# A change to a kernel

A Trainium2 kernel in raw Bass. Each change is traced through the code before it is run; then its result is given, and at the end why.

## The inputs

From the reference program:

~~~python
kernel_name = 'mk_sandwich_d1_jaxref_r8_6a6fe5'
~~~

The reference program's inputs, by name, type and shape:

~~~text
L0_attn_x: float32 [4, 512, 128]
L0_attn_w_qkv: float32 [384, 128]
L0_attn_w_out: float32 [128, 128]
L0_ffn_router_w: float32 [128, 8]
L0_ffn_w1: float32 [8, 128, 128]
L0_ffn_w2: float32 [8, 128, 128]
L0_ffn_shared_gate_up: float32 [128, 256]
L0_ffn_shared_down: float32 [128, 128]
L0_ffn_shared_gate_w: float32 [128, 1]
~~~

## The kernel

This version passes the check below. Parts that the changes do not touch are left out, as marked.

~~~python
import math
from contextlib import ExitStack
import concourse.bass as bass
from concourse import mybir
F32 = mybir.dt.float32
F32R = mybir.dt.float32r
U32 = mybir.dt.uint32
ACT = mybir.ActivationFunctionType
ALU = mybir.AluOpType
AX = mybir.AxisListType
P = 128
B, T, D = 4, 512, 128
NT = T // P
HT = NT // 2
TH = T // 2
H, HD = 16, 8
G = 4
HG = H // G
KEYS = 64
KB = NT * KEYS
KH = KB // 2
PARTS = 3
SNAKE = 23
E = 8
RC = E + 2
VW = 32
QSCALE = float(HD) ** -0.5
EPS = 1e-5
ADDED = 4
TANH = 4
MROW = 96
C_ID = 0
C_HM = C_ID + P
C_ONE = C_HM + HG
C_VM = C_ONE + G * HG
C_IO = C_VM + 2
C_END = C_IO + E
def hidden_bank(n):
    if n == E + 4:
        return 1
    return 4 + n % 2 if n < E + 2 else (2, 4, 3)[(n - E - 2) % 3]
def output_bank(m, tile=0):
    if m == (E + 1) * B - 1 and tile >= HT:
        return 0
    return (3, 0)[m % 2] if m < E + 1 else 5 + (m - E - 1) % 3
def scalar_k(b, k):
    return k in ((-1, 1, 3) if b == B - 1 else (-1, 1, 3, 5))
def weighted(m, tiles=NT):
    b, k = m // (E + 1), m % (E + 1) - 1
    mine = [(c, j) for c in range(B) for j in range(-1, E) if scalar_k(c, j) == scalar_k(b, k)]
    return "yb" if scalar_k(b, k) else "ya", NT * mine.index((b, k)) + tiles
def made(b, k):
    if b == 0:
        return ("sh0", k + 2) if k < TANH else ("sh", k - TANH + 1)
    return "sh", E - TANH + (E + 1) * (b - 1) + k + 2
def program(nc, x, w_qkvT, w_outT, router_w, w1, w2, gate_up, down, gate_w, xp, consts, out):
    with ExitStack() as ctx:
        def sb(name, shape, dt=F32):
            return ctx.enter_context(nc.sbuf_tensor(name, shape, dt))
        def sem(name):
            return ctx.enter_context(nc.semaphore(name))
        cst = sb("cst", [P, C_END])
        sel = sb("sel", [P, G, 8, 32], F32R)
        X = sb("X", [P, B, NT, D])
        XP = sb("XP", [P, B, NT, D])
        XN = sb("XN", [P, 2, NT, D])
        xT = sb("xT", [P, T])
# ... lines 68 to 73 left out
        xk = sb("xk", [P, NT, P])
        Qs = sb("Qs", [P, 2, G, T], F32R)
        Ks = sb("Ks", [P, G, KB], F32R)
        Kb = sb("Kb", [P, 2, G, NT, HG, KEYS], F32R)
        Vb = sb("Vb", [P, 2, NT, H // 2, VW])
        AVs = sb("AVs", [P, 2, 2 * P])
        kone = sb("kone", [P, G, HG, KEYS], F32R)
        negm = sb("negm", [P, 2, NT, H])
        Mq = sb("Mq", [P, 2, NT, P], F32R)
        Pr = sb("Pr", [P, 4, 4, P])
        rden = sb("rden", [P, 2, 2, H, 2])
        Y = sb("Y", [P, NT, D])
        O = sb("O", [P, 2, NT, D])
        oT = sb("oT", [P, T])
        TR = sb("TR", [P, B, NT, D])
        X3 = sb("X3", [P, NT, D])
        XH = sb("XH", [P, B, T], F32R)
        XL = sb("XL", [P, B, T], F32R)
# ... lines 92 to 107 left out
        FO = XN
        LG = sb("LG", [P, B, NT, RC])
        DL = sb("DL", [P, B, NT, E + 1])
        EX = sb("EX", [P, B, NT, E + 1])
        EZ = sb("EZ", [P, B, NT])
        PB = sb("PB", [P, B, NT, E])
        M8 = sb("M8", [P, B, NT, 8])
        I8 = sb("I8", [P, B, NT, 8], U32)
        EQ = sb("EQ", [P, B, 2, NT, E])
        CW = sb("CW", [P, B, NT, E])
        nmx = sb("nmx", [P, B, 3, NT])
        SG = sb("SG", [P, B, NT])
        mh = sb("mh", [P, B, NT])
        ST = sb("ST", [P, 4, B, NT, 6])
        MV = sb("MV", [P, 4, B, NT, 2])
        VE = sb("VE", [P, 4, B, NT])
        RS = sb("RS", [P, 4, B, NT])
        NM = sb("NM", [P, 4, B, NT])
        nhalf = sb("nhalf", [P, NT])
        warm = sb("warm", [P, 1])
        base = sb("base", [P, NT, E + 1])
        ps = [ctx.enter_context(nc.psum_tensor(f"bank{i}", [P, 512], F32)) for i in range(8)]
        S1, S2 = ps[0:2], ps[2:4]
        PA, PBk = ps[4], ps[5]
        PC, PD = ps[6], ps[7]
        names = ("yz selz ld_cst ld_wqkv ld_wout ld_w1 ld_w2 ld_gu ld_dwn ld_rw "
                 "selr kones vzero vones mzero nhalf_set base_set "
                 "w1hs w1ls guhs guls rwhs rwls rwz rwsz "
                 "xn xT_ps xT qc xk qh ql kc kh kl v_ps vb qs_ps qs_a ks_ps ks kb_d "
                 "s1 mx mq mT_ps mev_a mev_d s2 ex pv avc at rd on oT_ps oTs y yr tr x3n x3T_ps x3h x3l rt lg "
                 "nx dl ez sm iv pb m8 i8 eq eqs cw sg "
                 "yc h th_s sh0 sh hp ys ya yb pa fa f1 f2 mh_s fo cen trm").split()
        S = {n: sem(n) for n in names}
        ld_x = [sem(f"ld_x{b}") for b in range(B)]
        ld_xp = [sem(f"ld_xp{b}") for b in range(B)]
        st, ag, ve, pw, nm = ([sem(f"{n}{k}") for k in range(4)] for n in ("st", "ag", "ve", "pw", "nm"))
        stored = [sem(f"stored{b}") for b in range(B)]
        ld_x0 = [sem(f"ld_x0_{h}") for h in range(2)]
        k_in = [sem(f"k_in{b}") for b in range(B)]
        q_in = [sem(f"q_in{b}") for b in range(B)]
        kdma = [sem(f"kdma{u}") for u in range(2)]
        ident = cst[:, C_ID:C_ID + P]
        x_v = x.rearrange("b (t p) d -> b p t d", p=P)
        xp_v = xp.rearrange("b (t p) d -> b p t d", p=P)
        out_v = out.rearrange("b (t p) d -> b p t d", p=P)
        def bank(t, n, w=P):
            return t[:, 0:n * w].rearrange("p (n w) -> p n w", n=n)
        def y_bank(b):
            return PA if b + 1 < B - 1 else S1[0]
        def x3_bank(b):
            return PA if b + 2 < B - 1 else S1[1]
        def s2_bank(n):
            return n % 2 if n < 8 * (B - 1) else 0
        def wait_made(engine, b, k):
            name, value = made(b, k)
            engine.wait_ge(S[name], value)
        def wait_weighted(engine, m):
            name, value = weighted(m)
            engine.wait_ge(S[name], value)
        block = ctx.enter_context(nc.Block())
        @block.sync
        def _(sp):
            sp.dma_start(XP[:, 0, HT:NT], xp_v[0][:, HT:NT]).then_inc(ld_x0[1], 16)
            sp.dma_start(wqkv_n[:], w_qkvT.rearrange("d (c n) -> d c n", c=3)).then_inc(S["ld_wqkv"], 16)
            sp.dma_start(XP[:, 1], xp_v[1]).then_inc(ld_xp[1], 16)
            for b in range(2, B):
                sp.dma_start(XP[:, b], xp_v[b]).then_inc(ld_xp[b], 16)
            sp.dma_start(rwn[:, 0:E], router_w).then_inc(S["ld_rw"], 16)
            sp.dma_start(rwn[:, E:E + 1], gate_w).then_inc(S["ld_rw"], 16)
            sp.dma_start(gun[:], gate_up.rearrange("d (c f) -> d c f", c=2)).then_inc(S["ld_gu"], 16)
            def q_place(b):
                if b >= 2:
                    sp.wait_ge(S["s2"], 8 * (b - 1))
                for j in range(PARTS):
                    sp.wait_ge(S["ql" if j == 2 else "qh"], b + 2)
                    sp.dma_start(Qs[32 * j:32 * j + 32, b % 2].bitcast(F32),
                                 (qcl if j == 2 else qch)[:].bitcast(F32)).then_inc(q_in[b], 16)
            def k_place(b):
                sp.wait_ge(S["kb_d"], HG * (b + 1))
                for j in (0, 2, 1):
                    sp.wait_ge(S["kl" if j == 1 else "kh"], b + 2)
                    sp.dma_start(Ks[32 * j:32 * j + 32].bitcast(F32),
                                 (kcl if j == 1 else kch)[:].bitcast(F32)).then_inc(k_in[b], 16)
            def key_ones(u):
                if u == 0:
                    sp.wait_ge(S["kones"], 1)
                for s in range(NT):
                    sp.dma_start(Kb[MROW:P, u, :, s].bitcast(F32), kone[MROW:P].bitcast(F32)).then_inc(kdma[u], 16)
            key_ones(0)
            k_place(1)
            q_place(1)
            sp.dma_start(w1n[:], w1.rearrange("e d f -> d e f")).then_inc(S["ld_w1"], 16)
            key_ones(1)
            sp.dma_start(woT[:], w_outT).then_inc(S["ld_wout"], 16)
            k_place(2)
            q_place(2)
            for b in range(B):
                sp.dma_start(X[:, b], x_v[b]).then_inc(ld_x[b], 16)
            sp.dma_start(w2n[:], w2.rearrange("e f d -> f e d")).then_inc(S["ld_w2"], 16)
            sp.dma_start(dwn[:], down).then_inc(S["ld_dwn"], 16)
            k_place(3)
            q_place(3)
            for b in range(B - 1):
                sp.wait_ge(S["f2"], NT * (b + 1))
                sp.dma_start(out_v[b], FO[:, b % 2]).then_inc(stored[b], 16)
            for h in range(2):
                sp.wait_ge(S["fo"], HT * (h + 1))
                sp.dma_start(out_v[B - 1][:, HT * h:HT * (h + 1)],
                             FO[:, (B - 1) % 2, HT * h:HT * (h + 1)]).then_inc(stored[B - 1], 16)
            for b in range(B):
                sp.wait_ge(stored[b], 16 if b < B - 1 else 32)
        @block.gpsimd
        def _(pool):
            nc.gpsimd.memset(nhalf[:], -0.5).then_inc(S["nhalf_set"], 1)
            nc.gpsimd.memset(base[:, :, 0:E], math.e).then_inc(S["base_set"], 1)
            nc.gpsimd.memset(base[:, :, E:E + 1], 1 / math.e).then_inc(S["base_set"], 1)
            nc.gpsimd.memset(rwn[:, E + 1:RC], 0.0).then_inc(S["rwz"], 1)
            nc.gpsimd.memset(Vb[:], 0.0).then_inc(S["vzero"], 1)
            pool.wait_ge(S["vzero"], 1)
            for j in range(2):
                for u in range(2):
                    nc.gpsimd.memset(Vb[KEYS * j:KEYS * (j + 1), u, :, :, 2 * HD + j:2 * HD + j + 1],
                                     1.0).then_inc(S["vones"], 1)
            def w_low(lo, full, hi, hs_, n, signal):
                pool.wait_ge(hs_, n)
                nc.gpsimd.tensor_tensor(lo, full, hi.bitcast(F32), ALU.subtract).then_inc(signal, 1)
            def key_columns(b):
                if b >= 1:
                    pool.wait_ge(S["v_ps"], b)
                pool.wait_ge(S["xT"], b + 2)
                nc.gpsimd.tensor_copy(
                    xk[:].rearrange("p s (two k) -> p s two k", two=2),
                    xT[:, 0:T:2].rearrange("p (s k) -> p s k", s=NT).unsqueeze(2)
                    .to_broadcast([P, NT, 2, KEYS])).then_inc(S["xk"], 1)
            def router_exp(b):
                pool.wait_ge(S["base_set"], 2)
                pool.wait_ge(S["dl"], 2 * (b + 1))
                nc.gpsimd.tensor_tensor(EX[:, b], base[:], DL[:, b], ALU.pow).then_inc(S["ez"], 2)
            def add_rows(b):
                pool.wait_ge(pw[1], b + 1)
                pool.wait_ge(S["xn"], NT * (b + 1))
                nc.gpsimd.tensor_tensor(TR[:, b], Y[:], RS[:, 1, b].unsqueeze(2).to_broadcast([P, NT, D]),
                                        ALU.mult).then_inc(S["yr"], 1)
                pool.wait_ge(S["yr"], b + 1)
                pool.wait_ge(ld_x[b], 16)
                nc.gpsimd.tensor_tensor(TR[:, b], TR[:, b], X[:, b], ALU.add).then_inc(S["tr"], NT)
            def powers_0(h):
                t0, t1 = HT * h, HT * (h + 1)
                pool.wait_ge(ve[0], h + 1)
                if h == 0:
                    pool.wait_ge(S["nhalf_set"], 1)
                    pool.wait_ge(S["vones"], 4)
                nc.gpsimd.tensor_tensor(RS[:, 0, 0, t0:t1], VE[:, 0, 0, t0:t1], nhalf[:, t0:t1],
                                        ALU.pow).then_inc(pw[0], 1)
            def powers(k, b):
                pool.wait_ge(ve[k], b + 2 if k == 0 else b + 1)
                nc.gpsimd.tensor_tensor(RS[:, k, b], VE[:, k, b], nhalf[:], ALU.pow).then_inc(pw[k], 1)
            def router_low():
                w_low(rwl, rwn[:], rwh, S["rwhs"], 1, S["rwls"])
            def shared_low():
                w_low(gul[:], gun[:], guh[:], S["guhs"], 1, S["guls"])
            def experts_low():
                w_low(w1l[:], w1n[:], w1h[:], S["w1hs"], 1, S["w1ls"])
            def add_weighted(b):
                for j in (1, 2) if b < B - 1 else (1,):
                    pool.wait_ge(S["yb"], weighted((E + 1) * b + 2 * j + 2)[1])
                    if j == 2:
                        pool.wait_ge(S["pa"], 2 * b + 1)
                    nc.gpsimd.tensor_tensor(Tm[:, 0], Tm[:, 0], Tm[:, j], ALU.add).then_inc(S["pa"], 1)
            powers_0(0)
            powers_0(1)
            powers(0, 1)
            key_columns(0)
            key_columns(1)
            powers(0, 2)
            router_low()
            shared_low()
            for i in range(B):
                if i >= 1:
                    powers(1, i - 1)
                    add_rows(i - 1)
                if i + 2 < B:
                    key_columns(i + 2)
                if i == 0:
                    powers(0, 3)
                if i >= 1:
                    powers(2, i - 1)
                if i == B - 1:
                    add_weighted(0)
                if i == 1:
                    experts_low()
            router_exp(B - 2)
            for b in range(B - 1):
                powers(3, b)
# ... lines 302 to 308 left out
            for h in range(2):
                pool.wait_ge(ve[3], B + h)
                nc.gpsimd.tensor_tensor(RS[:, 3, B - 1, HT * h:HT * (h + 1)], VE[:, 3, B - 1, HT * h:HT * (h + 1)],
                                        nhalf[:, 0:HT], ALU.pow).then_inc(pw[3], 1)
        @block.tensor
        def _(pe):
            mm, tp = nc.tensor.matmul, nc.tensor.transpose
            def warm_up(n, width, to=S1[0]):
                for _ in range(n):
                    mm(to[:, 0:width], Y[:, 0], Y[:].rearrange("p t d -> p (t d)")[:, 0:width], start=True, stop=True)
            def split3(out_, wh, wl, vh, vl):
                mm(out_, wh, vh, start=True, stop=False)
                mm(out_, wl, vh, start=False, stop=False)
                return mm(out_, wh, vl, start=False, stop=True)
            def x_T_0(h):
                if h == 0:
                    pe.wait_ge(S["ld_cst"], 16)
                for t in range(HT):
                    pe.wait_ge(S["xn"], HT * h + t + 1)
                    i = tp((PA, PBk)[h][:, t * P:(t + 1) * P], XN[:, 0, HT * h + t], ident)
                i.then_inc(S["xT_ps"], 1)
            def qkv_0(h):
                pe.wait_ge(S["xT"], h + 1)
                if h == 0:
                    pe.wait_ge(S["ld_wqkv"], 16)
                t0, t1 = TH * h, TH * (h + 1)
                mm((PD, S2[1])[h][:, 0:KH], wqkv_n[:, 1], xT[:, t0:t1:2], start=True, stop=True).then_inc(S["kc"], 1)
                mm((PC, S2[0])[h][:, 0:TH], wqkv_n[:, 0], xT[:, t0:t1], start=True, stop=True).then_inc(S["qc"], 1)
            def select_k_0(h):
                if h == 0:
                    pe.wait_ge(S["selr"], 2)
                pe.wait_ge(S["kh"], h + 1)
                pe.wait_ge(S["kl"], h + 1)
                for g in range(G):
                    o = (PA, PBk)[h][0:MROW, g * KH:(g + 1) * KH]
                    mm(o, sel[:, g, 4:7], kch[:, KH * h:KH * (h + 1)], start=True, stop=False)
                    i = mm(o, sel[:, g, 5:8], kcl[:, KH * h:KH * (h + 1)], start=False, stop=True)
                i.then_inc(S["ks_ps"], 1)
            def select_q_0(h, pair):
                pe.wait_ge(S["qh"], h + 1)
                pe.wait_ge(S["ql"], h + 1)
                for j in range(2):
                    o = ((PC, PD), S2)[h][pair][0:MROW, j * TH:(j + 1) * TH]
                    mm(o, sel[:, 2 * pair + j, 0:3], qch[:, TH * h:TH * (h + 1)], start=True, stop=False)
                    i = mm(o, sel[:, 2 * pair + j, 2:5], qcl[:, TH * h:TH * (h + 1)], start=False, stop=True)
                i.then_inc(S["qs_ps"], 1)
            def x_T(b):
                if b == 1:
                    pe.wait_ge(S["ks"], 1)
                else:
                    pe.wait_ge(S["kl"], b + 1)
                if b >= 3:
                    pe.wait_ge(S["yc"], b - 2)
                for t in range(NT):
                    pe.wait_ge(S["xn"], NT * b + t + 1)
                    i = tp(PA[:, t * P:(t + 1) * P], XN[:, b % 2, t], ident)
                i.then_inc(S["xT_ps"], 1)
            def q_project(b):
                pe.wait_ge(S["xT"], b + 2)
                pe.wait_ge(*((S["ks"], 2) if b == 1 else (S["vb"], 2 * b)))
                mm(PBk[:], wqkv_n[:, 0], xT[:], start=True, stop=True).then_inc(S["qc"], 1)
            def k_project(b):
                pe.wait_ge(S["xT"], b + 2)
                mm(PA[:, 0:KB], wqkv_n[:, 1], xT[:, 0:T:2], start=True, stop=True).then_inc(S["kc"], 1)
            def values(b):
                pe.wait_ge(*((S["ql"], b + 2) if b else (S["qs_a"], 2)))
                pe.wait_ge(S["xk"], b + 1)
                for s in range(NT):
                    i = mm((PBk if b else PD)[:, s * P:(s + 1) * P], xk[:, s], wqkv_n[:, 2], start=True, stop=True)
                i.then_inc(S["v_ps"], 1)
            def scores_q(b, s, halves=(0, 1)):
                for half in halves:
                    n = (b * NT + s) * 2 + half
                    if b == 0:
                        pe.wait_ge(S["qs_a"], 2 * (s // HT) + half + 1)
                        pe.wait_ge(S["kb_d"], HG * (s // HT + 1))
                    else:
                        pe.wait_ge(q_in[b], 16 * PARTS)
                        pe.wait_ge(S["kb_d"], HG * (b + 2))
                    if n >= 2:
                        pe.wait_ge(S["mx"], n - 1)
                    for j in range(2):
                        g = 2 * half + j
                        i = mm(S1[n % 2][:, j * 256:(j + 1) * 256], Qs[0:MROW, b % 2, g, s * P:(s + 1) * P],
                               Kb[0:MROW, b % 2, g, s], start=True, stop=True)
                    i.then_inc(S["s1"], 1)
            def max_T(b):
                pe.wait_ge(S["mq"], 2 * (b + 1))
                if b >= 1:
                    pe.wait_ge(S["avc"], NT * b)
                for s in range(NT):
                    i = tp(PC[:, s * P:(s + 1) * P], Mq[:, b % 2, s].bitcast(F32), ident)
                i.then_inc(S["mT_ps"], 1)
            def scores_k(b, s, halves=(0, 1)):
                for half in halves:
                    n = (b * NT + s) * 2 + half
                    pe.wait_ge(*((S["mev_d"], b + 1) if half else (S["mev_a"], 2 * b + 2)))
                    if b < 2 and s == 0 and half == 0:
                        pe.wait_ge(kdma[b], 16 * NT)
                    if n >= 2:
                        pe.wait_ge(S["ex"], n if b == B - 1 else n - 1)
                    for j in range(4):
                        g, pr = 2 * half + j // 2, j % 2
                        i = mm(S2[s2_bank(n)][:, j * P:(j + 1) * P],
                               Kb[:, b % 2, g, s, 2 * pr:2 * pr + 2],
                               Qs[:, b % 2, g, s * P:(s + 1) * P], start=True, stop=True)
                    i.then_inc(S["s2"], 1)
            def attend(b, s):
                if s == 0:
                    pe.wait_ge(S["mev_a"], 2 * b + 2)
                if NT * b + s >= 1:
                    pe.wait_ge(S["avc"], NT * b + s)
                pe.wait_ge(S["vb"], 2 * (b + 1))
                pe.wait_ge(S["vones"], 4)
                for half in range(2):
                    n = (b * NT + s) * 2 + half
# ... lines 425 to 429 left out
            def attend_T(b, s):
                pe.wait_ge(S["avc"], NT * b + s + 1)
                if s == 0:
                    pe.wait_ge(*((S["oTs"], b) if b else (S["vb"], 2)))
                if s == 2:
                    pe.wait_ge(S["on"], 2 * b + 1)
                for half in range(2):
                    c = (s % 2) * 2 * P + half * P
                    i = tp(PD[:, c:c + P], AVs[:, s % 2, half * P:(half + 1) * P], ident)
                i.then_inc(S["at"], 1)
            def output_T(b):
                pe.wait_ge(S["on"], 2 * (b + 1))
                for s in range(NT):
                    i = tp(PD[:, s * P:(s + 1) * P], O[:, b % 2, s], ident)
                i.then_inc(S["oT_ps"], 1)
# ... lines 445 to 584 left out
            def gate(b):
                if b == 0:
                    pe.wait_ge(S["guhs"], 1)
                    pe.wait_ge(S["guls"], 1)
                hidden((E + 2) * b, guh[:, 0], gul[:, 0], b)
            def up(b):
                hidden((E + 2) * b + 1, guh[:, 1], gul[:, 1], b)
            def expert_h(b, e):
                if b == 0 and e == 0:
                    pe.wait_ge(S["w1hs"], 1)
                    pe.wait_ge(S["w1ls"], 1)
                hidden((E + 2) * b + 2 + e, w1h[:, e], w1l[:, e], b)
            def shared_o(b):
                pe.wait_ge(S["hp"], b + 1)
                if b == 0:
                    pe.wait_ge(S["ld_dwn"], 16)
                outputs((E + 1) * b, (hs0 if b == 0 else hs)[:, 3], dwn[:])
            def expert_o(b, e):
                wait_made(pe, b, e)
                if b == 0 and e == 0:
                    pe.wait_ge(S["ld_w2"], 16)
                outputs((E + 1) * b + 1 + e, (hs0 if b == 0 else hs)[:, e % 3], w2n[:, e])
# ... lines 607 to 669 left out
        def _(act):
            A = nc.scalar.activation
            act.dma_start(XP[:, 0, 0:HT], xp_v[0][:, 0:HT]).then_inc(ld_x0[0], 16)
            act.dma_start(cst[:], consts).then_inc(S["ld_cst"], 16)
            def normalise_x_0(h):
                act.wait_ge(nm[0], h + 1)
                act.wait_ge(ld_x0[h], 16)
                for t in range(HT * h, HT * (h + 1)):
                    A(XN[:, 0, t], XP[:, 0, t], ACT.Identity, scale=RS[:, 0, 0, t:t + 1],
                      bias=NM[:, 0, 0, t:t + 1]).then_inc(S["xn"], 1)
            def x_copy_0(h):
                act.wait_ge(S["xT_ps"], h + 1)
                A(xT[:, TH * h:TH * (h + 1)], (PA, PBk)[h][:, 0:TH], ACT.Copy).then_inc(S["xT"], 1)
            def k_high_0(h):
                act.wait_ge(S["kc"], h + 1)
                A(kch[:, KH * h:KH * (h + 1)], (PD, S2[1])[h][:, 0:KH], ACT.Copy).then_inc(S["kh"], 1)
            def q_high_0(h):
                act.wait_ge(S["qc"], h + 1)
                A(qch[:, TH * h:TH * (h + 1)], (PC, S2[0])[h][:, 0:TH], ACT.Copy, scale=QSCALE).then_inc(S["qh"], 1)
            def k_rows_0(h):
                act.wait_ge(S["ks_ps"], h + 1)
                A(Ks[0:MROW, :, KH * h:KH * (h + 1)], (PA, PBk)[h][0:MROW, :].rearrange("p (g n) -> p g n", g=G),
                  ACT.Copy).then_inc(S["ks"], 1)
            def q_rows_0(h, pair):
                act.wait_ge(S["qs_ps"], 2 * h + pair + 1)
                A(Qs[0:MROW, 0, 2 * pair:2 * pair + 2, TH * h:TH * (h + 1)],
                  ((PC, PD), S2)[h][pair][0:MROW, :].rearrange("p (g n) -> p g n", g=2),
                  ACT.Copy).then_inc(S["qs_a"], 1)
            def normalise_x(b, tiles=range(NT)):
                act.wait_ge(nm[0], b + 2)
                act.wait_ge(ld_xp[b], 16)
                if b >= 2:
                    act.wait_ge(S["xT_ps"], b)
                for t in tiles:
                    A(XN[:, b % 2, t], XP[:, b, t], ACT.Identity, scale=RS[:, 0, b, t:t + 1],
                      bias=NM[:, 0, b, t:t + 1]).then_inc(S["xn"], 1)
            def x_copy(b):
                act.wait_ge(S["xT_ps"], b + 2)
                act.wait_ge(*((S["qc"], 2) if b == 1 else (S["kc"], b + 1)))
                act.wait_ge(S["xk"], b)
                A(xT[:], PA[:], ACT.Copy).then_inc(S["xT"], 1)
            def max_rows(b, groups=(0, 1)):
                act.wait_ge(S["mT_ps"], b + 1)
                if b >= 2:
                    act.wait_ge(S["s2"], 8 * (b - 1))
                for g in groups:
                    A(Qs[MROW:P, b % 2, g], PC[MROW:P, 0:T], ACT.Copy).then_inc(S["mev_a"], 1)
            def q_high(b):
                act.wait_ge(S["qc"], b + 2)
                if b == 1:
                    act.wait_ge(S["qs_ps"], G)
                else:
                    act.wait_ge(q_in[b - 1], 16 * PARTS)
                A(qch[:], PBk[:], ACT.Copy, scale=QSCALE).then_inc(S["qh"], 1)
            def k_high(b):
                act.wait_ge(S["kc"], b + 2)
                if b == 1:
                    act.wait_ge(S["ks_ps"], 2)
                else:
                    act.wait_ge(k_in[b - 1], 16 * PARTS)
                A(kch[:], PA[:, 0:KB], ACT.Copy).then_inc(S["kh"], 1)
            def o_copy(b):
                act.wait_ge(S["oT_ps"], b + 1)
                if b >= 1:
                    act.wait_ge(S["y"], b)
                A(oT[:], PD[:], ACT.Copy).then_inc(S["oTs"], 1)
            def y_copy(b):
                act.wait_ge(S["y"], b + 1)
                if b >= 1:
                    act.wait_ge(S["tr"], NT * b)
                A(Y[:], bank(y_bank(b), NT), ACT.Copy).then_inc(S["yc"], 1)
            def v_blocks(b):
                act.wait_ge(S["v_ps"], b + 1)
                if b == 0:
                    act.wait_ge(S["vones"], 4)
                if b >= 2:
                    act.wait_ge(S["pv"], NT * (b - 1))
                v = (PBk if b else PD)[:].rearrange("p (j two c) -> p j two c", two=2, c=HD)
                o = Vb[:, b % 2].rearrange("p s j c -> p (s j) c")
                for j in range(2):
                    A(o[:, :, j * HD:(j + 1) * HD], v[:, :, j], ACT.Copy,
                      scale=cst[:, C_VM + j:C_VM + j + 1]).then_inc(S["vb"], 1)
            def attended(b, s):
                n = NT * b + s
                act.wait_ge(S["pv"], n + 1)
                if n >= 2:
                    act.wait_ge(S["at"], n - 1)
                A(AVs[:, s % 2], PC[:, (s % 2) * 2 * P:(s % 2 + 1) * 2 * P], ACT.Copy).then_inc(S["avc"], 1)
            def exps(b, s, halves=(0, 1)):
                for half in halves:
                    n = (b * NT + s) * 2 + half
                    act.wait_ge(S["s2"], n + 1)
                    if n >= 4:
                        act.wait_ge(S["pv"], (n - 4) // 2 + 1)
                    A(Pr[:, n % 4], bank(S2[s2_bank(n)], 4), ACT.Exp).then_inc(S["ex"], 1)
            def normalise_3(b, tiles=range(NT)):
                act.wait_ge(nm[2], b + 1)
                if b >= 1:
                    act.wait_ge(S["x3T_ps"], b)
                for t in tiles:
                    A(X3[:, t], TR[:, b, t], ACT.Identity, scale=RS[:, 2, b, t:t + 1],
                      bias=NM[:, 2, b, t:t + 1]).then_inc(S["x3n"], 1)
            def x3_high(b):
                act.wait_ge(S["x3T_ps"], b + 1)
                A(XH[:, b], x3_bank(b)[:], ACT.Copy).then_inc(S["x3h"], 1)
            def key_ones():
                A(kone[MROW:P], cst[MROW:P, C_ONE:C_ONE + G * HG].rearrange("p (g h) -> p g h", g=G).unsqueeze(3)
                  .to_broadcast([P - MROW, G, HG, KEYS]), ACT.Copy).then_inc(S["kones"], 1)
            def router_high():
                act.wait_ge(S["ld_rw"], 32)
                act.wait_ge(S["rwz"], 1)
                A(rwh, rwn[:], ACT.Copy).then_inc(S["rwhs"], 1)
            def shared_high():
                act.wait_ge(S["ld_gu"], 16)
                A(guh[:], gun[:], ACT.Copy).then_inc(S["guhs"], 1)
            def experts_high():
                act.wait_ge(S["ld_w1"], 16)
                A(w1h[:], w1n[:], ACT.Copy).then_inc(S["w1hs"], 1)
            def router_exp(b):
                act.wait_ge(S["dl"], 2 * (b + 1))
                A(EX[:, b, :, 0:E], DL[:, b, :, 0:E], ACT.Exp).then_inc(S["ez"], 1)
                A(EX[:, b, :, E:E + 1], DL[:, b, :, E:E + 1], ACT.Exp, scale=-1.0).then_inc(S["ez"], 1)
            act.wait_ge(S["nhalf_set"], 1)
            A(warm[:], nhalf[:, 0:1], ACT.Exp)
            act.wait_ge(S["ld_cst"], 16)
            act.wait_ge(S["selz"], 1)
            eye = ident.rearrange("p (c g) -> p g c", g=G).unsqueeze(2).to_broadcast([P, G, 2, 32])
            A(sel[:, :, 0:2], eye, ACT.Copy).then_inc(S["selr"], 1)
            A(sel[:, :, 4:8:2], eye, ACT.Copy).then_inc(S["selr"], 1)
            normalise_x_0(0)
            x_copy_0(0)
            normalise_x_0(1)
            k_high_0(0)
            q_high_0(0)
            x_copy_0(1)
            k_rows_0(0)
# ... lines 806 to 808 left out
            q_rows_0(0, 1)
            normalise_x(1)
            k_rows_0(1)
            x_copy(1)
            q_rows_0(1, 0)
            q_rows_0(1, 1)
            key_ones()
            v_blocks(0)
            router_high()
            shared_high()
            q_high(1)
            k_high(1)
            for i in range(B - 1):
# ... lines 822 to 853 left out
            def tanh(k):
                n, m = (0, 0) if k < 0 else (k + 2, k + 1)
                act.wait_ge(S["h"], n + 1)
                if m == 0:
                    act.wait_ge(S["s2"], 8 * (B - 1))
                if m >= 2:
                    act.wait_ge(S["sh0"], m - 1)
                A(th[:, m % 2], ps[hidden_bank(n)][:], ACT.Tanh, scale=0.5).then_inc(S["th_s"], 1)
# ... lines 862 to 890 left out
            def last_shift():
                b = B - 1
                act.wait_ge(ve[2], B)
                for t in range(NT):
                    A(TR[:, b, t], TR[:, b, t], ACT.Identity, bias=NM[:, 1, b, t:t + 1]).then_inc(S["trm"], 1)
            def finish_out(b, t0=0, t1=NT):
                act.wait_ge(S["mh_s"], 2 * (b + 1) + (2 if t0 else 0))
                if b >= 2:
                    act.wait_ge(stored[b - 2], 16)
                for t in range(t0, t1):
                    act.wait_ge(S["f1"], NT * b + t + 1)
                    A(FO[:, b % 2, t], acc[:, b, t], ACT.Identity, bias=mh[:, b, t:t + 1]).then_inc(S["f2"], 1)
# ... lines 903 to 954 left out
        def _(dve):
            V = nc.vector
            def spread(k, b, tiles, t0=0, t1=NT):
                for t in range(t0, t1):
                    V.bn_stats(ST[:, k, b, t], tiles[t]).then_inc(st[k], 1)
            def gather(k, b, t0=0, t1=NT):
                for t in range(t0, t1):
                    dve.wait_ge(st[k], NT * b + t + 1)
                    V.bn_aggr(MV[:, k, b, t], ST[:, k, b, t]).then_inc(ag[k], 1)
                dve.wait_ge(ag[k], NT * b + t1)
                V.tensor_scalar(VE[:, k, b, t0:t1], MV[:, k, b, t0:t1, 1], EPS, None, ALU.add).then_inc(ve[k], 1)
            def stats(k, b, tiles, t0=0, t1=NT):
                spread(k, b, tiles, t0, t1)
                gather(k, b, t0, t1)
            def neg_mean_0(h):
                t0, t1 = HT * h, HT * (h + 1)
                dve.wait_ge(pw[0], h + 1)
                V.scalar_tensor_tensor(out=NM[:, 0, 0, t0:t1], in0=MV[:, 0, 0, t0:t1, 0], scalar=-1.0,
                                       in1=RS[:, 0, 0, t0:t1], op0=ALU.mult, op1=ALU.mult).then_inc(nm[0], 1)
            def k_low_0(h):
                n0, n1 = KH * h, KH * (h + 1)
                dve.wait_ge(S["kh"], h + 1)
                V.tensor_tensor(kcl[:, n0:n1], (PD, S2[1])[h][:, 0:KH], kch[:, n0:n1].bitcast(F32),
                                ALU.subtract).then_inc(S["kl"], 1)
            def q_low_0(h):
                t0, t1 = TH * h, TH * (h + 1)
                dve.wait_ge(S["qh"], h + 1)
                V.scalar_tensor_tensor(out=qcl[:, t0:t1], in0=(PC, S2[0])[h][:, 0:TH], scalar=QSCALE,
                                       in1=qch[:, t0:t1].bitcast(F32),
                                       op0=ALU.mult, op1=ALU.subtract).then_inc(S["ql"], 1)
            def k_blocks_0(h, heads):
                dve.wait_ge(S["ks"], h + 1)
                for j in heads:
                    V.tensor_scalar(Kb[0:MROW, 0, :, HT * h:HT * (h + 1), j],
                                    Ks[0:MROW, :, KH * h:KH * (h + 1)].bitcast(F32)
                                    .rearrange("p g (s k) -> p g s k", k=KEYS),
                                    cst[0:MROW, C_HM + j:C_HM + j + 1], None, ALU.mult).then_inc(S["kb_d"], 1)
            def neg_mean(k, b):
                dve.wait_ge(pw[k], b + 2 if k == 0 else b + 1)
                V.scalar_tensor_tensor(out=NM[:, k, b], in0=MV[:, k, b, :, 0], scalar=-1.0, in1=RS[:, k, b],
                                       op0=ALU.mult, op1=ALU.mult).then_inc(nm[k], 1)
            def stats_0(h):
                dve.wait_ge(ld_x0[h], 16)
                stats(0, 0, [XP[:, 0, t] for t in range(NT)], HT * h, HT * (h + 1))
            def spread_x(b):
                dve.wait_ge(ld_xp[b], 16)
                spread(0, b, [XP[:, b, t] for t in range(NT)])
            def q_low(b):
                dve.wait_ge(S["qh"], b + 2)
                if b == 1:
                    dve.wait_ge(S["qs_ps"], G)
                else:
                    dve.wait_ge(q_in[b - 1], 16 * PARTS)
                V.scalar_tensor_tensor(out=qcl[:], in0=PBk[:], scalar=QSCALE, in1=qch[:].bitcast(F32),
                                       op0=ALU.mult, op1=ALU.subtract).then_inc(S["ql"], 1)
            def k_low(b):
                dve.wait_ge(S["kh"], b + 2)
                if b == 1:
                    dve.wait_ge(S["ks_ps"], 2)
                else:
                    dve.wait_ge(k_in[b - 1], 16 * PARTS)
                V.tensor_tensor(kcl[:], PA[:, 0:KB], kch[:].bitcast(F32), ALU.subtract).then_inc(S["kl"], 1)
            def k_blocks(b, heads=range(HG)):
                dve.wait_ge(k_in[b], 16 * PARTS)
                if b >= 2:
                    dve.wait_ge(S["s2"], 8 * (b - 1))
                for h in heads:
                    V.tensor_scalar(Kb[0:MROW, b % 2, :, :, h].rearrange("p g s k -> p (g s) k"),
                                    Ks[0:MROW].bitcast(F32).rearrange("p g (s k) -> p (g s) k", k=KEYS),
                                    cst[0:MROW, C_HM + h:C_HM + h + 1], None, ALU.mult).then_inc(S["kb_d"], 1)
            def max_rows(b):
                dve.wait_ge(S["mev_a"], 2 * b + 1)
                if b >= 2:
                    dve.wait_ge(S["s2"], 8 * (b - 1))
                V.tensor_copy(Qs[MROW:P, b % 2, 2:4], Qs[MROW:P, b % 2, 0:1].bitcast(F32)
                              .to_broadcast([P - MROW, 2, T])).then_inc(S["mev_d"], 1)
            def maxima(b, s, halves=(0, 1)):
                for half in halves:
                    n = (b * NT + s) * 2 + half
                    dve.wait_ge(S["s1"], n + 1)
                    V.tensor_reduce(negm[:, b % 2, s, 8 * half:8 * half + 8], bank(S1[n % 2], 8, KEYS), AX.X,
                                    ALU.max, negate=True).then_inc(S["mx"], 1)
            def max_split(b):
                dve.wait_ge(S["mx"], 8 * (b + 1))
                if b == 0:
                    dve.wait_ge(S["mzero"], 1)
                V.tensor_copy(Mq[:, b % 2, :, MROW:MROW + H], negm[:, b % 2]).then_inc(S["mq"], 1)
                dve.wait_ge(S["mq"], 2 * b + 1)
                V.tensor_tensor(Mq[:, b % 2, :, MROW + H:P], negm[:, b % 2],
                                Mq[:, b % 2, :, MROW:MROW + H].bitcast(F32), ALU.subtract).then_inc(S["mq"], 1)
            def divide(b, c):
                dve.wait_ge(S["at"], NT * b + 2 * c + 2)
                o = PD[:].rearrange("p (j w) -> p j w", w=VW)
                V.reciprocal(rden[:, b % 2, c], o[:, :, 2 * HD:2 * HD + 2]).then_inc(S["rd"], 1)
                dve.wait_ge(S["rd"], 2 * b + c + 1)
                V.tensor_tensor(O[:, b % 2, 2 * c:2 * c + 2].rearrange("p s (j two d) -> p (s j) two d", two=2, d=HD),
                                o[:, :, 0:2 * HD].rearrange("p j (two d) -> p j two d", two=2),
                                rden[:, b % 2, c].unsqueeze(3).to_broadcast([P, H, 2, HD]),
                                ALU.mult).then_inc(S["on"], 1)
            def spread_y(b):
                dve.wait_ge(S["yc"], b + 1)
                spread(1, b, [Y[:, t] for t in range(NT)])
            def spread_r(b):
                dve.wait_ge(S["tr"], NT * (b + 1))
                spread(2, b, [TR[:, b, t] for t in range(NT)])
            def x3_low(b):
                dve.wait_ge(S["x3h"], b + 1)
                V.tensor_tensor(XL[:, b], x3_bank(b)[:], XH[:, b].bitcast(F32), ALU.subtract).then_inc(S["x3l"], 1)
            def logits(b):
                dve.wait_ge(S["rt"], b + 1)
                V.tensor_reduce(LG[:, b], x3_bank(b)[:, 0:NT * 2 * RC].rearrange("p (t two c) -> p t c two", t=NT, two=2),
                                AX.X, ALU.add).then_inc(S["lg"], 1)
            def largest_logit(b):
                dve.wait_ge(S["lg"], b + 1)
                V.tensor_reduce(nmx[:, b, 0], LG[:, b, :, 0:E], AX.X, ALU.max, negate=True).then_inc(S["nx"], 1)
            def below_largest(b):
                dve.wait_ge(S["nx"], b + 1)
                V.tensor_tensor(DL[:, b, :, 0:E], LG[:, b, :, 0:E], nmx[:, b, 0].unsqueeze(2).to_broadcast([P, NT, E]),
                                ALU.add).then_inc(S["dl"], 1)
                V.tensor_copy(DL[:, b, :, E:E + 1], LG[:, b, :, E:E + 1]).then_inc(S["dl"], 1)
            def wide(a):
                return a.unsqueeze(2).to_broadcast([P, NT, E])
            def router_sums(b):
                dve.wait_ge(S["ez"], 2 * (b + 1))
                V.tensor_scalar(EZ[:, b], EX[:, b, :, E], 1.0, None, ALU.add).then_inc(S["sm"], 1)
                V.tensor_reduce(nmx[:, b, 1], EX[:, b, :, 0:E], AX.X, ALU.add).then_inc(S["sm"], 1)
            def router_inverse(b):
                dve.wait_ge(S["sm"], 2 * (b + 1))
                V.reciprocal(SG[:, b], EZ[:, b]).then_inc(S["sg"], 1)
                V.reciprocal(nmx[:, b, 2], nmx[:, b, 1]).then_inc(S["iv"], 1)
            def probabilities(b):
                dve.wait_ge(S["iv"], b + 1)
                V.tensor_tensor(PB[:, b], EX[:, b, :, 0:E], wide(nmx[:, b, 2]), ALU.mult).then_inc(S["pb"], 1)
            def largest_two(b):
                dve.wait_ge(S["pb"], b + 1)
                for t in range(NT):
                    V.max(M8[:, b, t], PB[:, b, t]).then_inc(S["m8"], 1)
            def their_experts(b):
                for t in range(NT):
                    dve.wait_ge(S["m8"], NT * b + t + 1)
                    V.max_index(I8[:, b, t], M8[:, b, t], PB[:, b, t]).then_inc(S["i8"], 1)
            def chosen(b):
                dve.wait_ge(S["i8"], NT * (b + 1))
                iota = cst[:, C_IO:C_IO + E].unsqueeze(1).to_broadcast([P, NT, E])
                for j in range(2):
                    V.tensor_tensor(EQ[:, b, j], iota, wide(I8[:, b, :, j]), ALU.is_equal).then_inc(S["eq"], 1)
            def combine(b):
                dve.wait_ge(S["eq"], 2 * (b + 1))
                V.tensor_tensor(EQ[:, b, 0], EQ[:, b, 0], EQ[:, b, 1], ALU.add).then_inc(S["eqs"], 1)
            def expert_weights(b):
                dve.wait_ge(S["eqs"], b + 1)
                half = TANH if b == 0 else 0
                for e0, e1, c in ((0, half, 0.5), (half, E, 1.0)):
                    if e1 > e0:
                        V.scalar_tensor_tensor(out=CW[:, b, :, e0:e1], in0=EQ[:, b, 0, :, e0:e1], scalar=c,
                                               in1=PB[:, b, :, e0:e1], op0=ALU.mult, op1=ALU.mult).then_inc(S["cw"], 1)
            V.memset(Y[:], 0.0).then_inc(S["yz"], 1)
            V.memset(sel[:].bitcast(F32), 0.0).then_inc(S["selz"], 1)
            V.memset(Mq[:].bitcast(F32), 0.0).then_inc(S["mzero"], 1)
            V.memset(rws[:, 2].bitcast(F32), 0.0).then_inc(S["rwsz"], 1)
            stats_0(0)
# ... lines 1116 to 1134 left out
            maxima(0, 3)
            max_split(0)
            k_blocks(1, (0, 1))
            for i in range(B - 1):
                p1 = i + 2 < B
                max_rows(i)
                if i == 0:
                    k_blocks(1, (2, 3))
                maxima(i + 1, 0)
                if i == 0:
                    spread_x(2)
                    gather(0, 2)
                maxima(i + 1, 1)
                if i == 0:
# ... lines 1149 to 1193 left out
            def add_other(b):
                dve.wait_ge(S["pa"], 2 * (b + 1) - (b == B - 1))
                dve.wait_ge(S["ya"], weighted((E + 1) * b + (ADDED if b == B - 1 else E - 1) + 1)[1])
                V.tensor_tensor(acc[:, b], acc[:, b], Tm[:, 0], ALU.add).then_inc(S["fa"], 1)
            def norm_out(b):
                dve.wait_ge(S["ya"], weighted((E + 1) * b + E)[1])
                dve.wait_ge(S["fa"], b + 1)
                stats(3, b, [acc[:, b, t] for t in range(NT)])
# ... lines 1202 to 1238 left out
            def silu_0(k):
                n, m = (0, 0) if k < 0 else (k + 2, k + 1)
                dve.wait_ge(S["th_s"], m + 1)
                if k >= 3:
                    dve.wait_ge(S["ys"], k - 1)
                V.scalar_tensor_tensor(out=hs0[:, k % 3 if k >= 0 else 3], in0=th[:, m % 2], scalar=1.0,
                                       in1=ps[hidden_bank(n)][:], op0=ALU.add, op1=ALU.mult).then_inc(S["sh0"], 1)
            def gated(b):
                n = (E + 2) * b + 1
                dve.wait_ge(S["h"], n + 1)
                wait_made(dve, b, -1)
                h_ = (hs0 if b == 0 else hs)[:, 3]
                V.scalar_tensor_tensor(out=h_, in0=h_, scalar=0.5 if b == 0 else 1.0, in1=ps[hidden_bank(n)][:],
                                       op0=ALU.mult, op1=ALU.mult).then_inc(S["hp"], 1)
# ... lines 1253 to 1353 left out
def constants():
    import numpy as np
    c = np.zeros((P, C_END), np.float32)
    eye = np.eye(P, dtype=np.float32)
    c[:, C_ID:C_ID + P] = eye
    p = np.arange(P)
    for h in range(HG):
        c[:MROW, C_HM + h] = (p[:MROW] % 32) // HD == h
    for h in range(H):
        c[MROW:, C_ONE + h] = (p[MROW:] - MROW) % H == h
    for j in range(2):
        half = (p // KEYS == j).astype(np.float32)
        c[:, C_VM + j] = half
    c[:, C_IO:C_IO + E] = np.arange(E)
    return c
def snake_order():
    import numpy as np
    rows = -(-T // SNAKE)
    grid = np.arange(rows * SNAKE).reshape(rows, SNAKE)
    grid[1::2] = grid[1::2, ::-1]
    flat = grid.reshape(-1)
    return flat[flat < T]
_INS = ["L0_attn_x", "L0_attn_w_qkv", "L0_attn_w_out", "L0_ffn_router_w", "L0_ffn_w1", "L0_ffn_w2",
        "L0_ffn_shared_gate_up", "L0_ffn_shared_down", "L0_ffn_shared_gate_w"]
def kernel(**inputs):
# ... lines 1379 to 1390 left out
    for n, a in named:
        arrays[f"in_{n}"] = a
        args.append(nc.dram_tensor(f"in_{n}", a.shape, mybir.dt.from_np(a.dtype), kind="ExternalInput").ap())
    out = nc.dram_tensor("out", (B, T, D), F32, kind="ExternalOutput").ap()
# ... lines 1395 to 1398 left out
~~~

## The check

Each version is built for the chip and then run in the instruction-level simulator with its race detector on. The run must end, and the outputs must be finite and agree with the reference within bounds. A version can fail by a data race, a semaphore race, a deadlock, NaN or inf, wrong values, a read of memory that it has not written, or a refusal by the build. The simulator fills memory that was never written with NaN and refuses most reads of bytes that still belong to an earlier tile.

## Change 1, to the kernel above

~~~diff
--- before.py
+++ after.py
@@ -20,6 +20,8 @@
 KB = NT * KEYS
 KH = KB // 2
 PARTS = 3
+KD = 2
+KP = HG - KD
 SNAKE = 23
 E = 8
 RC = E + 2
@@ -32,9 +34,10 @@
 C_ID = 0
 C_HM = C_ID + P
 C_ONE = C_HM + HG
-C_VM = C_ONE + G * HG
+C_VM = C_ONE
 C_IO = C_VM + 2
-C_END = C_IO + E
+C_GM = C_IO + E
+C_END = C_GM + G
 def hidden_bank(n):
     if n == E + 4:
         return 1
@@ -77,7 +80,6 @@
         Kb = sb("Kb", [P, 2, G, NT, HG, KEYS], F32R)
         Vb = sb("Vb", [P, 2, NT, H // 2, VW])
         AVs = sb("AVs", [P, 2, 2 * P])
-        kone = sb("kone", [P, G, HG, KEYS], F32R)
         negm = sb("negm", [P, 2, NT, H])
         Mq = sb("Mq", [P, 2, NT, P], F32R)
         Pr = sb("Pr", [P, 4, 4, P])
@@ -131,9 +133,9 @@
         PA, PBk = ps[4], ps[5]
         PC, PD = ps[6], ps[7]
         names = ("yz selz ld_cst ld_wqkv ld_wout ld_w1 ld_w2 ld_gu ld_dwn ld_rw "
-                 "selr kones vzero vones mzero nhalf_set base_set "
+                 "selr vzero vones mzero nhalf_set base_set "
                  "w1hs w1ls guhs guls rwhs rwls rwz rwsz "
-                 "xn xT_ps xT qc xk qh ql kc kh kl v_ps vb qs_ps qs_a ks_ps ks kb_d "
+                 "xn xT_ps xT qc xk qh ql kc kh kl v_ps vb qs_ps qs_a ks_ps ks ksf kb_d kb_p "
                  "s1 mx mq mT_ps mev_a mev_d s2 ex pv avc at rd on oT_ps oTs y yr tr x3n x3T_ps x3h x3l rt lg "
                  "nx dl ez sm iv pb m8 i8 eq eqs cw sg "
                  "yc h th_s sh0 sh hp ys ya yb pa fa f1 f2 mh_s fo cen trm").split()
@@ -145,7 +147,6 @@
         ld_x0 = [sem(f"ld_x0_{h}") for h in range(2)]
         k_in = [sem(f"k_in{b}") for b in range(B)]
         q_in = [sem(f"q_in{b}") for b in range(B)]
-        kdma = [sem(f"kdma{u}") for u in range(2)]
         ident = cst[:, C_ID:C_ID + P]
         x_v = x.rearrange("b (t p) d -> b p t d", p=P)
         xp_v = xp.rearrange("b (t p) d -> b p t d", p=P)
@@ -183,21 +184,16 @@
                     sp.dma_start(Qs[32 * j:32 * j + 32, b % 2].bitcast(F32),
                                  (qcl if j == 2 else qch)[:].bitcast(F32)).then_inc(q_in[b], 16)
             def k_place(b):
-                sp.wait_ge(S["kb_d"], HG * (b + 1))
+                sp.wait_ge(S["kb_d"], 2 * HG + KD * (b - 1))
+                if b >= 2:
+                    sp.wait_ge(S["kb_p"], KP * (b - 1))
                 for j in (0, 2, 1):
                     sp.wait_ge(S["kl" if j == 1 else "kh"], b + 2)
                     sp.dma_start(Ks[32 * j:32 * j + 32].bitcast(F32),
                                  (kcl if j == 1 else kch)[:].bitcast(F32)).then_inc(k_in[b], 16)
-            def key_ones(u):
-                if u == 0:
-                    sp.wait_ge(S["kones"], 1)
-                for s in range(NT):
-                    sp.dma_start(Kb[MROW:P, u, :, s].bitcast(F32), kone[MROW:P].bitcast(F32)).then_inc(kdma[u], 16)
-            key_ones(0)
             k_place(1)
             q_place(1)
             sp.dma_start(w1n[:], w1.rearrange("e d f -> d e f")).then_inc(S["ld_w1"], 16)
-            key_ones(1)
             sp.dma_start(woT[:], w_outT).then_inc(S["ld_wout"], 16)
             k_place(2)
             q_place(2)
@@ -231,6 +227,16 @@
             def w_low(lo, full, hi, hs_, n, signal):
                 pool.wait_ge(hs_, n)
                 nc.gpsimd.tensor_tensor(lo, full, hi.bitcast(F32), ALU.subtract).then_inc(signal, 1)
+            def k_blocks(b, heads):
+                pool.wait_ge(k_in[b], 16 * PARTS)
+                if b == 1:
+                    pool.wait_ge(S["ksf"], 1)
+                else:
+                    pool.wait_ge(S["s2"], 8 * (b - 1))
+                for h in heads:
+                    nc.gpsimd.tensor_scalar(Kb[:, b % 2, :, :, h].rearrange("p g s k -> p (g s) k"),
+                                            Ks[:].bitcast(F32).rearrange("p g (s k) -> p (g s) k", k=KEYS),
+                                            cst[:, C_HM + h:C_HM + h + 1], None, ALU.mult).then_inc(S["kb_p"], 1)
             def key_columns(b):
                 if b >= 1:
                     pool.wait_ge(S["v_ps"], b)
@@ -279,10 +285,13 @@
             powers(0, 1)
             key_columns(0)
             key_columns(1)
+            k_blocks(1, (2, 3))
             powers(0, 2)
             router_low()
             shared_low()
             for i in range(B):
+                if 1 <= i < B - 1:
+                    k_blocks(i + 1, (2, 3))
                 if i >= 1:
                     powers(1, i - 1)
                     add_rows(i - 1)
@@ -384,7 +393,8 @@
                         pe.wait_ge(S["kb_d"], HG * (s // HT + 1))
                     else:
                         pe.wait_ge(q_in[b], 16 * PARTS)
-                        pe.wait_ge(S["kb_d"], HG * (b + 2))
+                        pe.wait_ge(S["kb_d"], 2 * HG + KD * b)
+                        pe.wait_ge(S["kb_p"], KP * b)
                     if n >= 2:
                         pe.wait_ge(S["mx"], n - 1)
                     for j in range(2):
@@ -403,8 +413,8 @@
                 for half in halves:
                     n = (b * NT + s) * 2 + half
                     pe.wait_ge(*((S["mev_d"], b + 1) if half else (S["mev_a"], 2 * b + 2)))
-                    if b < 2 and s == 0 and half == 0:
-                        pe.wait_ge(kdma[b], 16 * NT)
+                    if b == 0 and s == 0 and half == 0:
+                        pe.wait_ge(S["kb_d"], 2 * HG)
                     if n >= 2:
                         pe.wait_ge(S["ex"], n if b == B - 1 else n - 1)
                     for j in range(4):
@@ -772,9 +782,9 @@
             def x3_high(b):
                 act.wait_ge(S["x3T_ps"], b + 1)
                 A(XH[:, b], x3_bank(b)[:], ACT.Copy).then_inc(S["x3h"], 1)
-            def key_ones():
-                A(kone[MROW:P], cst[MROW:P, C_ONE:C_ONE + G * HG].rearrange("p (g h) -> p g h", g=G).unsqueeze(3)
-                  .to_broadcast([P - MROW, G, HG, KEYS]), ACT.Copy).then_inc(S["kones"], 1)
+            def key_rows_fill():
+                A(Ks[MROW:P], cst[MROW:P, C_GM:C_GM + G].unsqueeze(2).to_broadcast([P - MROW, G, KB]),
+                  ACT.Copy).then_inc(S["ksf"], 1)
             def router_high():
                 act.wait_ge(S["ld_rw"], 32)
                 act.wait_ge(S["rwz"], 1)
@@ -796,6 +806,7 @@
             eye = ident.rearrange("p (c g) -> p g c", g=G).unsqueeze(2).to_broadcast([P, G, 2, 32])
             A(sel[:, :, 0:2], eye, ACT.Copy).then_inc(S["selr"], 1)
             A(sel[:, :, 4:8:2], eye, ACT.Copy).then_inc(S["selr"], 1)
+            key_rows_fill()
             normalise_x_0(0)
             x_copy_0(0)
             normalise_x_0(1)
@@ -812,7 +823,6 @@
             x_copy(1)
             q_rows_0(1, 0)
             q_rows_0(1, 1)
-            key_ones()
             v_blocks(0)
             router_high()
             shared_high()
@@ -984,11 +994,12 @@
                                        op0=ALU.mult, op1=ALU.subtract).then_inc(S["ql"], 1)
             def k_blocks_0(h, heads):
                 dve.wait_ge(S["ks"], h + 1)
+                dve.wait_ge(S["ksf"], 1)
                 for j in heads:
-                    V.tensor_scalar(Kb[0:MROW, 0, :, HT * h:HT * (h + 1), j],
-                                    Ks[0:MROW, :, KH * h:KH * (h + 1)].bitcast(F32)
+                    V.tensor_scalar(Kb[:, 0, :, HT * h:HT * (h + 1), j],
+                                    Ks[:, :, KH * h:KH * (h + 1)].bitcast(F32)
                                     .rearrange("p g (s k) -> p g s k", k=KEYS),
-                                    cst[0:MROW, C_HM + j:C_HM + j + 1], None, ALU.mult).then_inc(S["kb_d"], 1)
+                                    cst[:, C_HM + j:C_HM + j + 1], None, ALU.mult).then_inc(S["kb_d"], 1)
             def neg_mean(k, b):
                 dve.wait_ge(pw[k], b + 2 if k == 0 else b + 1)
                 V.scalar_tensor_tensor(out=NM[:, k, b], in0=MV[:, k, b, :, 0], scalar=-1.0, in1=RS[:, k, b],
@@ -1014,14 +1025,14 @@
                 else:
                     dve.wait_ge(k_in[b - 1], 16 * PARTS)
                 V.tensor_tensor(kcl[:], PA[:, 0:KB], kch[:].bitcast(F32), ALU.subtract).then_inc(S["kl"], 1)
-            def k_blocks(b, heads=range(HG)):
+            def k_blocks(b, heads=range(KD)):
                 dve.wait_ge(k_in[b], 16 * PARTS)
                 if b >= 2:
                     dve.wait_ge(S["s2"], 8 * (b - 1))
                 for h in heads:
-                    V.tensor_scalar(Kb[0:MROW, b % 2, :, :, h].rearrange("p g s k -> p (g s) k"),
-                                    Ks[0:MROW].bitcast(F32).rearrange("p g (s k) -> p (g s) k", k=KEYS),
-                                    cst[0:MROW, C_HM + h:C_HM + h + 1], None, ALU.mult).then_inc(S["kb_d"], 1)
+                    V.tensor_scalar(Kb[:, b % 2, :, :, h].rearrange("p g s k -> p (g s) k"),
+                                    Ks[:].bitcast(F32).rearrange("p g (s k) -> p (g s) k", k=KEYS),
+                                    cst[:, C_HM + h:C_HM + h + 1], None, ALU.mult).then_inc(S["kb_d"], 1)
             def max_rows(b):
                 dve.wait_ge(S["mev_a"], 2 * b + 1)
                 if b >= 2:
@@ -1138,8 +1149,6 @@
             for i in range(B - 1):
                 p1 = i + 2 < B
                 max_rows(i)
-                if i == 0:
-                    k_blocks(1, (2, 3))
                 maxima(i + 1, 0)
                 if i == 0:
                     spread_x(2)
@@ -1359,8 +1368,9 @@
     p = np.arange(P)
     for h in range(HG):
         c[:MROW, C_HM + h] = (p[:MROW] % 32) // HD == h
-    for h in range(H):
-        c[MROW:, C_ONE + h] = (p[MROW:] - MROW) % H == h
+        c[MROW:, C_HM + h] = p[MROW:] % HG == h
+    for g in range(G):
+        c[MROW:, C_GM + g] = (p[MROW:] - MROW) % H // HG == g
     for j in range(2):
         half = (p // KEYS == j).astype(np.float32)
         c[:, C_VM + j] = half
~~~

### Trace

**Step 1. Hunks in diff order.**
- Constants: KD = 2, KP = 2; C_VM = C_ONE; new C_GM after C_IO; C_END changes.
- `kone` removed; semaphores `kones` and `kdma` removed; `ksf` and `kb_p` added.
- SP: `k_place` waits change; both `key_ones` calls go.
- Pool: new `k_blocks(b, heads)`, called for b = 1 before the loop and for b = 2, 3 at i = 1, 2.
- PE: `scores_q` waits on kb_d and kb_p; `scores_k` waits on kb_d instead of kdma.
- ACT: `key_rows_fill` writes Ks[96:128] and raises ksf; `key_ones` goes.
- DVE: `k_blocks_0` and `k_blocks` cover 128 partitions; the default is heads 0, 1; the call for heads 2, 3 goes.
- `constants()`: new C_HM rows and new C_GM columns.

**Step 2. Columns.** C_ID = 0, C_HM = 128, C_ONE = C_VM = 132, C_IO = 134, C_GM = 142, C_END = 146. The old end was 158. No ranges overlap: VM takes 132–133, IO 134–141, GM 142–145. The printed users of C_ONE were `key_ones` and `constants()`, and both are replaced. The consts allocation in `kernel` is left out; `constants()` builds [P, C_END].

**Step 3. Do rows 96–127 of Kb get the old values?** The old value was 1 where (p−96) % 16 == 4g+h. The new value is Ks[p,g] · C_HM[p,h], that is ((p−96)%16)//4 == g times p%4 == h. Since 96 % 4 = 0, p%4 equals (p−96)%4. For p = 101, the offset 5 gives g = 1, h = 1, and 4·1+1 = 5. For p = 127, the offset 15 gives g = 3, h = 3. The products are exact zeros and ones, so the values match.

**Step 4. Who writes Ks[96:128] before it is read?** `A(Ks[MROW:P], cst[MROW:P, C_GM:C_GM + G]...)` does, placed after `act.wait_ge(S["ld_cst"], 16)`. The shapes are [32, 4, 256] on both sides, starting at partition 96. Later writers are `k_rows_0`, on Ks[0:96], and `k_place`, on rows 32j to 32j+31 for j = 0..2, ending at 95. The filled rows therefore survive. First readers: `k_blocks_0` has `dve.wait_ge(S["ksf"], 1)`; Pool at b = 1 has `pool.wait_ge(S["ksf"], 1)`. DVE's `k_blocks(1, ...)` follows `k_blocks_0` on the same engine, whose wait already covers it: k_in[1] itself needs kb_d = 8. The cst reads are covered too, because ACT had passed ld_cst before raising ksf.

**Step 5. Counts.** `k_blocks_0` gives 2 halves × 4 heads = 8 = 2·HG. DVE then adds 2 per batch: 10, 12, 14. Pool's kb_p goes 2, 4, 6.
- `k_place(1)` waits kb_d ≥ 8. `k_place(2)` waits 10 and kb_p ≥ 2. `k_place(3)` waits 12 and 4. Each requires all readers of the previous Ks rows to finish.
- `scores_q(1)` waits 10 and 2; `scores_q(2)` 12 and 4; `scores_q(3)` 14 and 6, which are the totals.

The left-out DVE calls for batches 2 and 3 must use the default heads for this to hold; the edited default `range(KD)` agrees with that.

**Step 6. Are the kb_p waits unambiguous?** Only Pool increments it. Its batch-2 increments need k_in[2], and `k_place(2)` first needs kb_p ≥ 2. So the pairs cannot mix. ksf has one increment. kb_d comes from DVE alone.

**Step 7. Removed kdma wait.** It guarded rows 96–127 for `scores_k` at b = 0 and 1. At b = 0, `pe.wait_ge(S["kb_d"], 2 * HG)` covers all eight writes. At b = 1, mev_a ≥ 4 follows mq, which follows the maxima of `scores_q(1)`, whose waits are kb_d ≥ 10 and kb_p ≥ 2, issued earlier on PE. Batches 2 and 3 follow the same chain.

**Step 8. Is Kb overwritten while still in use?** Pool at b = 2 writes Kb[:, 0] after `pool.wait_ge(S["s2"], 8)`, so all eight batch-0 `scores_k` groups are done. At b = 3 it waits for 16, batch 1. The batch's `scores_q` reads are earlier matmuls, and the Trainium skill's TensorE page states that matmuls start and complete in program order. At b = 1, Kb[:, 1] has had no earlier reader. DVE writes heads 0, 1 and Pool heads 2, 3, so their bytes are disjoint.

**Step 9. Can Pool block on k_in[1] for ever?** Before that point Pool has done powers_0, powers(0, 1), key_columns(0) and key_columns(1). k_in[1] needs kh ≥ 3 and kl ≥ 3. `k_high(1)` waits kc ≥ 3, hence xT ≥ 3; `x_copy(1)` needs xk ≥ 1 and xT_ps ≥ 3, with normalise_x(1) fed by powers(0, 1). ACT's router_high needs rwz, which Pool raised at the start. Nothing printed on that chain needs powers(0, 2), router_low or shared_low. DVE's own `k_blocks(1, (0, 1))` stands before gather(0, 2), so DVE too reaches k_in[1] before needing powers(0, 2).

**Step 10. Can Pool block on k_in[2] or s2 at i = 1?** After `k_blocks(2)` come powers(1, 0), add_rows(0), key_columns(3). The chain to k_in[2] uses kb_p ≥ 2, nm[0] from powers(0, 2), and xk ≥ 2, all earlier on Pool. s2 ≥ 8 is the end of batch-0 scoring, which y(0) needs, so it precedes what powers(1, 0) waits for. Could DVE wait for tr of batch 0 before `k_low(2)`? Those DVE lines are left out. The printed `maxima(i + 1, 0)` at i = 1 forces k_blocks(2) into DVE iteration 0, while add_rows(0) belongs to Pool iteration 1; the paired layout leaves no printed cycle. At i = 2, k_in[3] needs x_T(3), which needs yc ≥ 1, and xk ≥ 3; neither needs add_rows(1). s2 ≥ 16 likewise precedes y(1).

**Step 11. Operand legality.** Pool's `tensor_scalar` reads Ks, cst[P, 1] and writes Kb, all in SBUF; the PSUM ban does not apply. The (g s) merge is regular: the g stride is NT times the s stride. The Trainium skill does not say whether Pool takes this form with a pointer scalar; it names no prohibition, which alone settles nothing, so a small doubt stays. DVE's tensor and scalar inputs start at partition 0, the same quadrant. SBUF use shrinks by kone's 4 KiB per partition.

**Step 12. Weighing.** No fault is found. The riskiest new access is Pool's write of Kb heads 2, 3 beside PE's reads; it is closed by `pe.wait_ge(S["kb_p"], KP * b)` on one side and `pool.wait_ge(S["s2"], 8 * (b - 1))` on the other. The remaining risks are a queue-order cycle through left-out DVE or ACT lines, and the Pool operand form. The forecast is a pass.

Verdict before the run: it passes the check (chance of passing: 85 in 100).

### Result

The version passed the check.

## Why change 1 passed

A near version deadlocked:

~~~text
DeadlockException: Deadlock detected!
simulate(): machine quiescent with 23 timeline(s) still parked — deadlock:
  core 0 I-151: parked on SemWait { wait: SyncWait { sync_type: semaphore, id: 212, ant_name: Some("ve0"), wait_mode: sem_ge_imm, wait_value: Some(4), wait_reg: None }, receive_overhead_ns: 35 }
  core 0 I-1638: parked on SemWait { wait: SyncWait { sync_type: semaphore, id: 149, ant_name: Some("s2"), wait_mode: sem_ge_imm, wait_value: Some(3), wait_reg: None }, receive_overhead_ns: 8 }
  core 0 I-2235: parked on SemWait { wait: SyncWait { sync_type: semaphore, id: 143, ant_name: Some("s1"), wait_mode: sem_ge_imm, wait_value: Some(9), wait_reg: None }, receive_overhead_ns: 7 }
[cut]
~~~

From that version to this one:

~~~diff
--- before.py
+++ after.py
@@ -286,9 +286,11 @@
             key_columns(0)
             key_columns(1)
+            k_blocks(1, (2, 3))
             powers(0, 2)
             router_low()
             shared_low()
-            k_blocks(1, (2, 3))
             for i in range(B):
+                if 1 <= i < B - 1:
+                    k_blocks(i + 1, (2, 3))
                 if i >= 1:
                     powers(1, i - 1)
@@ -300,6 +302,4 @@
                 if i >= 1:
                     powers(2, i - 1)
-                if 1 <= i < B - 1:
-                    k_blocks(i + 1, (2, 3))
                 if i == B - 1:
                     add_weighted(0)
~~~

The change gives heads 2 and 3 of each later key block to Pool, and Pool works in queue order. The weak place is where that call stands: `k_blocks(1, (2, 3))` ahead of `powers(0, 2)`.

The near version put it after `powers(0, 2)`. The diff also moves the later calls, for batches 2 and 3, to the head of their loop turns; the parked wait stands before the loop, so the message does not test that second move. There I-151 is parked on `ve0` ≥ 4, which is likely Pool in `powers(0, 2)`: `b + 2` = 4. The fourth `ve0` increment is DVE's `gather(0, 2)`, placed after `maxima(1, 0)`. That call has n = 8 and waits for s1 ≥ 9, as I-2235 does. The ninth s1 comes from `scores_q(1, 0)` on PE, which first needs `pe.wait_ge(S["kb_p"], KP * b)`, that is kb_p ≥ 2. Only Pool's `k_blocks(1, (2, 3))` supplies that, and it stood behind the parked wait. I-1638, s2 ≥ 3, is likely ACT in `exps(0, 1)`, held up behind the same PE wait; PE's call order is left out.

With the call moved ahead, kb_p reaches 2 without `powers(0, 2)`, and k_in[1] does not depend on that call either. The rule comes from the code: a wait holds back everything later on its engine's queue. The message does not name engines or a pair.

On a chip. No chip run of this version is shown, and a pass in the simulator leaves that open.

The trace in hindsight. The forecast was right. Step 9 decided it: "Nothing printed on that chain needs powers(0, 2)" holds on recount: k_in[1] needs kh ≥ 3, kl ≥ 3 and kb_d ≥ 8, and Pool has already given xk ≥ 1. 

Step 9 did not follow the return path, from `gather(0, 2)` through s1 ≥ 9 to kb_p ≥ 2, which makes the call's position necessary; step 12 named Kb's bytes as the main risk instead and mentioned a queue cycle only in general.

The result settles, for build and simulator, the Pool operand form doubted in step 11 and the possible cycle through left-out lines. Steps 2, 5 and 10 rested partly on such lines: the consts allocation, DVE's later `k_blocks` calls and its loop order.

To carry over. When work moves to another engine's in-order queue, check that each wait placed before it can be met without that work's own signal, following the chain through every engine that waits for the signal.
